# A change to a kernel

A Trainium2 kernel in raw Bass. Each change is traced through the code before it is run; then its result is given, and at the end why.

## The inputs

From the reference program:

~~~python
kernel_name = 'mk_xattn_ffn_d1_seqx_r4_265d83'
~~~

The reference program's inputs, by name, type and shape:

~~~text
x: float32 [16, 128, 256]
ctx_1024: float32 [16, 128, 256]
L0_xattn_igate_kernel: float32 [768, 8]
L0_xattn_igate_bias: float32 [8]
L0_xattn_fgate_kernel: float32 [768, 8]
L0_xattn_fgate_bias: float32 [8]
L0_ffn_switch_w: float32 [256, 8]
L0_ffn_switch_b: float32 [8]
L0_ffn_w1: float32 [8, 256, 1024]
L0_ffn_b1: float32 [8, 1024]
L0_ffn_w2: float32 [8, 1024, 256]
L0_ffn_b2: float32 [8, 256]
~~~

## The kernel

This version passes the check below. Parts that the changes do not touch are left out, as marked.

~~~python
from contextlib import ExitStack
import concourse.bass as bass
from concourse import mybir
ALU = mybir.AluOpType
ACT = mybir.ActivationFunctionType
AX_X = mybir.AxisListType.X
F32 = mybir.dt.float32
F16 = mybir.dt.float16
BF16 = mybir.dt.bfloat16
I32 = mybir.dt.int32
U32 = mybir.dt.uint32
P = 128
NH = 8
HD = 32
G = P // HD
LN_EPS = 1e-5
MASKED = -1e30
TOKEN_SCALE = 2048.0
GW = 96
ds = bass.ds
def xattn_ffn_kernel(nc, x, ctx_in, ig_w, ig_b, fg_w, fg_b, sw_w, sw_b, w1, b1, w2, b2, out):
    B, S, D = x.shape
    E, _, F = w1.shape
    N = B * S
    KC = D // P
    FC = F // P
    NT = N // P
    TILES = NT + E - 1
    BH = B * NH
    TP = 24
    NOWHERE = 2 * N
    PAIRS = B // 2
    HALF = KC * F
    W1HI, W2HI, W1LO, W2LO = 0, HALF, 2 * HALF, 3 * HALF
    assert S == P and BH == P and KC == 2 and FC * D == HALF and E == PAIRS and E == NH
# ... lines 36 to 39 left out
    transposed_dram = nc.dram_tensor("transposed_dram", (B, P, 2 * D), F32, kind="Internal").ap()
# ... lines 41 to 43 left out
    with ExitStack() as stack:
        def sb(name, shape, dt=F32):
            return stack.enter_context(nc.sbuf_tensor(name, shape, dt))
        def sem(name):
            return stack.enter_context(nc.semaphore(name))
        psum = stack.enter_context(nc.psum_tensor("psum", [P, 8, 512], F32))
        weights = sb("weights", [P, E + 1, 4 * HALF], F16)
        rows = sb("rows", [P, B, D])
        ident = sb("ident", [P, P])
        ident16 = sb("ident16", [P, P], F16)
        identb = sb("identb", [P, P], BF16)
        upto = sb("upto", [P, P])
        before = sb("before", [P, P], BF16)
        ones32 = sb("ones32", [P, P])
        onesb = sb("onesb", [P, P], BF16)
        mask = sb("mask", [P, G, P], BF16)
        gates = sb("gates", [P, 2, BH])
        exp_negmax = sb("exp_negmax", [P, BH])
        logits = sb("logits", [P, B, E])
        gate_bias = sb("gate_bias", [P, 2, NH])
        router_bias = sb("router_bias", [P, E])
        router_w = sb("router_w", [P, KC, GW])
        b1_cols = sb("b1_cols", [P, E * FC])
        square_sums = sb("square_sums", [P, E, 2])
        partial_sums = sb("partial_sums", [P, 2])
        head_norm = sb("head_norm", [P, 2, NH])
        head_rms = sb("head_rms", [P, 2, NH])
        weight_scale = sb("weight_scale", [P, E, 2])
        eps_col = sb("eps_col", [P, 2])
        exponent = sb("exponent", [P, 2], I32)
        tile_expert = sb("tile_expert", [P, 32], I32)
        stat6 = sb("stat6", [P, 2, 6])
        moments = sb("moments", [P, 2, 2])
        WORDS = 9536
        shared = sb("shared", [P, WORDS])
        class Region:
            def __init__(self, at=0):
                self.at = at
            def __call__(self, shape, dt=F32):
# ... lines 83 to 85 left out
                words = n * (2 if dt in (F16, BF16) else 4) // 4
# ... lines 87 to 102 left out
        junk = r([HALF], F16)
# ... lines 104 to 118 left out
        magnitude, decayed, log1p, log_forget, cum, a_rows, run_max, rest, cum_max = (r([P]) for _ in range(9))
        r = Region()
        top, total, prob, position, smallest = (r([B]) for _ in range(5))
        diff, chance, key, onehot, place, totals_et, scan, inside, base_et, spare = (r([BH]) for _ in range(10))
        onehot_b = r([BH], BF16)
        zeros128 = r([P])
        expert_no = r([BH])
        tile_edge = r([P])
        tile_no = r([32, E])
# ... lines 128 to 136 stand in the diff
        spread = shared[:, r.at:r.at + B * 4 * TP // 2].bitcast(F16).rearrange("p (b v s) -> p b v s", b=B, v=4)
        r.at += B * 4 * TP // 2
        chosen = r([4 * TP])
        target_f = r([TP])
        gather_u = sb("gather_u", [P, TP], U32)
        scatter_u = sb("scatter_u", [P, TP], U32)
        probs = sb("probs", [P, TP])
        gather_now = sb("gather_now", [P, 4], U32)
        scatter_now = sb("scatter_now", [P, 4], U32)
        r = Region()
        tok16 = r([2, 2 * D], F16)
        tok_cols = r([2, 2 * KC * P], F16)
        hidden = r([2, FC * P])
        hid16 = r([2, 2 * FC * P], F16)
        y_tile = r([2, D])
        row_ring = r([4, D])
        b2_rows = r([E, D])
        gelu_scale = sb("gelu_scale", [P, E])
        hidden_scale = sb("hidden_scale", [P, E])
# ... lines 156 to 161 stand in the diff
        cum_ps, igt_ps, cmt_ps = psum[:, 5, 0:P], psum[:, 6, 0:P], psum[:, 7, 0:P]
        add_ps = [psum[:, 0, :], psum[:, 1, :]]
        score_ps = [psum[:, 2, :], psum[:, 3, :]]
        head_ps = [psum[:, 4, :], psum[:, 5, :]]
        ncols_ps = psum[:, 6, :]
# ... lines 167 to 173 stand in the diff
        tokc_ps = [psum[:, 4, 0:256].bitcast(F16), psum[:, 5, 0:256].bitcast(F16)]
        y_ps = [psum[:, 6, :], psum[:, 7, :]]
        gate_w_in = sem("gate_w_in")
# ... lines 177 to 179 left out
        b1_ready = sem("b1_ready")
# ... lines 181 to 200 left out
        vec2 = sem("vec2")
# ... lines 202 to 225 left out
        hi_ready = sem("hi_ready")
        lo_ready = sem("lo_ready")
        vec4 = sem("vec4")
# ... lines 229 to 234 stand in the diff
        route_ready = sem("route_ready")
        scales_ready = sem("scales_ready")
        x1_stored = sem("x1_stored")
# ... lines 238 to 254 left out
        def at(first, n):
            return slice(first, first + n) if isinstance(first, int) else ds(first, n)
# ... lines 257 to 266 left out
        def has(n, low, high):
            return not isinstance(n, int) or low <= n < high
        def peeled(eng, body, first, loop_first, loop_last, last):
            for i in range(first, loop_first):
                body(i)
            with eng.Fori(loop_first, loop_last) as i:
                body(i)
            for i in range(loop_last, last):
                body(i)
# ... lines 276 to 284 left out
        def in_fours(eng, body, first, stop, last):
            fours = (stop - first) // 4
            for s in range(first):
                body(s, s % 4)
            with eng.Fori(first // 4, first // 4 + fours) as i:
                for u in range(4):
                    body(4 * i + u, u)
            for s in range(first + 4 * fours, last):
                body(s, s % 4)
        class TileExperts:
# ... lines 295 to 297 left out
            def load(self, s, u):
                self.eng.reg_load(self.regs[u % 4], tile_expert[0:1, at(s, 1)])
                return self.of(u)
            def of(self, u):
                return self.eng.snap(self.regs[u % 4], min_val=0, max_val=E - 1)
# ... lines 303 to 305 left out
        def _(sp):
            def load(landed, source, i, q, target):
                if has(i, 1, PAIRS):
                    sp.wait_ge(landed[q], 16 * i)
                    sp.sem_inc(waited[2], 1)
                sp.dma_start(target, source[at(2 * i + q, 1)].rearrange("a s d -> (a s) d")).then_inc(landed[q], 16)
            def loads(i, m):
                for q in range(2):
                    if has(i, 0, PAIRS - 1):
                        load(x_in, x, i + 1, q, row(2 * (i + 1) + q, 0, D))
                    if has(i, 2, PAIRS):
# ... lines 317 to 325 stand in the diff
                    sp.wait_ge(landed, 16 * e)
                sp.dma_start(raw(e)[:, HALF * j:HALF * (j + 1)].rearrange("p (n d) -> p n d", n=n),
                             source[e]).then_inc(landed, 16)
            for q in range(2):
                load(x_in, x, 0, q, row(q, 0, D))
            in_twos(sp, loads, 2, PAIRS - 1, PAIRS)
            def qk_loads(i, q):
                b = 2 * i + q
                if has(i, 1, PAIRS):
                    sp.wait_ge(scores_done, KC * (b - 1))
                one = transposed_dram[at(b, 1)].rearrange("a p c -> (a p) c")
                for g in range(G):
                    sp.dma_start(q_diag[HD * g:HD * (g + 1), q, :].rearrange("p (k c) -> p k c", k=KC)[
                                     :, :, P * g:P * (g + 1)],
                                 one[HD * g:HD * (g + 1), 0:D].rearrange("p (k s) -> p k s", k=KC)
                                 ).then_inc(scores_in[q], 16)
                sp.dma_start(k_cols[:, q, :], one[:, D:2 * D]).then_inc(scores_in[q], 16)
# ... lines 343 to 355 left out
            def attention(i):
                early = isinstance(i, int) and i + 3 < E
                if early:
                    weight_load(i + 3, 0)
                if has(i, 1, PAIRS):
                    qk_loads(i, 0)
                    exponent_loads(i, 0)
                if has(i, 2, PAIRS + 1):
                    v_load(i - 1, 1)
                if early:
                    weight_load(i + 3, 1)
                if has(i, 1, PAIRS):
                    qk_loads(i, 1)
                    exponent_loads(i, 1)
                    v_load(i, 0)
                if has(i, 3, PAIRS + 3):
                    x1_store(i - 3)
                if has(i, 4, PAIRS + 4):
                    normed_store(i - 4)
# ... lines 375 to 390 left out
            sp.wait_ge(presets_ready, 1)
            for q in range(2):
                v_load(0, q)
# ... lines 394 to 406 stand in the diff
            attention(0)
            peeled(sp, attention, 1, 5, PAIRS, PAIRS + 4)
            sp.wait_ge(row_in[0], 16)
            sp.dma_start(b2_rows.rearrange("p e d -> p (e d)"),
                         b2.rearrange("e d -> (e d)").partition_broadcast(P)).then_inc(b2_in, 16)
            for q in range(2):
                sp.wait_ge(y_stored[q], 16 * ((TILES + 1 - q) // 2))
        @block.gpsimd
        def _(pool):
            chain = [0]
            def link(ins):
                chain[0] += 1
                ins.then_inc(pool_step, 1)
                pool.wait_ge(pool_step, chain[0])
# ... lines 421 to 423 left out
            nc.gpsimd.memset(ones32[:], 1.0)
# ... lines 425 to 428 left out
            nc.gpsimd.affine_select(out=upto[:], in_=ones32[:], compare_op=ALU.is_ge, fill=0.0, base=0,
# ... lines 430 to 446 left out
            def lo(e, h):
                pool.wait_ge(hi_ready, 2 * e + h + 1)
                if not (isinstance(e, int) and e == 0):
                    pool.wait_ge(lo_ready, 2 * e)
                nc.gpsimd.tensor_tensor(part(e, W1LO + HALF * h, HALF), raw(e)[:, HALF * h:HALF * (h + 1)],
                                        part(e, W1HI + HALF * h, HALF), ALU.subtract).then_inc(lo_ready, 1)
            def residual(j):
                by_head = heads.rearrange("p q (h d) -> p (q h) d", h=NH)
                pool.wait_ge(rms_ready, j + 1)
                nc.gpsimd.tensor_tensor(
                    by_head, by_head,
                    head_rms[:].rearrange("p q h -> p (q h)").unsqueeze(2).broadcast_to([P, 2 * NH, HD]),
                    ALU.mult).then_inc(heads_normed, 1)
                pool.wait_ge(heads_normed, j + 1)
                pool.sem_inc(waited[1], 1)
                two = rows[:, at(2 * j, 2), :]
                nc.gpsimd.tensor_tensor(two, two, heads, ALU.add).then_inc(x1_ready, 1)
            def attention(i):
# ... lines 465 to 473 stand in the diff
            nc.gpsimd.iota(tile_edge, pattern=[[0, E], [P, B]], base=0, channel_multiplier=0,
                           allow_small_or_imprecise_dtypes=True)
            nc.gpsimd.iota(tile_no, pattern=[[1, 32], [0, E]], base=0, channel_multiplier=0,
                           allow_small_or_imprecise_dtypes=True)
            nc.gpsimd.iota(place_no, pattern=[[1, P]], base=0, channel_multiplier=0,
                           allow_small_or_imprecise_dtypes=True)
            nc.gpsimd.iota(slot_no, pattern=[[1, TP]], base=0, channel_multiplier=0,
                           allow_small_or_imprecise_dtypes=True)
            nc.gpsimd.iota(values[:, :, 0], pattern=[[P, B]], base=1, channel_multiplier=1,
# ... lines 483 to 485 left out
            nc.gpsimd.tensor_tensor(spread, in_tile.unsqueeze(2).broadcast_to([P, B, 4, TP]),
                                    values.unsqueeze(3).broadcast_to([P, B, 4, TP]),
                                    ALU.mult).then_inc(spread_ready, 1)
# ... lines 489 to 493 left out
            def move_rows(s, u):
                if has(s, 0, TILES - 4):
# ... lines 496 to 498 left out
                if has(s, 4, TILES + 4):
                    pool.wait_ge(y_ready, s - 3)
                    pool.sem_inc(waited[1], 1)
                    pool.indirect_dma_start(out=out_f, out_offset=bass.IndirectOffsetOnAxis(
                        ap=scatter_now[:, u:u + 1], axis=0), in_=y_tile[:, u % 2, :], in_offset=None,
                        bounds_check=last_token, oob_is_err=False,
                        compute_op=ALU.add).then_inc(y_stored[u % 2], 16)
            pool.wait_ge(normed_stored, 16 * PAIRS)
            pool.wait_ge(x1_stored, 16 * PAIRS)
            pool.wait_ge(route_ready, 1)
            for s in range(4):
                gather(s, s, gather_u[:, s:s + 1])
            in_fours(pool, move_rows, 4, TILES - 4, TILES + 4)
        @block.scalar
        def _(act):
# ... lines 514 to 529 left out
            def columns(i):
                for q in range(2):
                    t = 2 * i + q
                    act.wait_ge(cols_done, t + 1)
                    if not (isinstance(i, int) and i == 0):
# ... lines 535 to 540 left out
            def squares(e, j):
                act.wait_ge((w1_in, w2_in)[j], 16 * (e + 1))
                if j == 0 and has(e, 1, E):
                    act.wait_ge(logits_done, e)
                if j == 1 or not (isinstance(e, int) and e == 0):
                    act.wait_ge(sq_done, 2 * e + j)
                nc.scalar.activation(junk, raw(e)[:, HALF * j:HALF * (j + 1)], ACT.Square,
                                     accum_out=partial_sums[:, j:j + 1]).then_inc(sq_done, 1)
            act.wait_ge(eps_ready, 1)
            norm_pair(0)
            act.dma_start(router_w[:, :, 0:E], sw_w.rearrange("(k p) e -> p k e", p=P)).then_inc(consts_in, 16)
            act.dma_start(b1_rows[0:E * FC, :], b1.rearrange("e (c p) -> (e c) p", p=P)).then_inc(consts_in, 16)
            act.dma_start(router_bias[:], sw_b.partition_broadcast(P)).then_inc(consts_in, 16)
# ... lines 554 to 565 stand in the diff
                for k in range(KC):
                    act.wait_ge(add_done, KC * b + k + 1)
                    if k == 0 and not (isinstance(b, int) and b < 2):
# ... lines 569 to 571 left out
            def hi(e, h):
                act.wait_ge(scaled, 2 * e + h + 1)
                if h == 0 and not (isinstance(e, int) and e == 0):
# ... lines 575 to 577 left out
            def attention(i):
                if has(i, 0, PAIRS):
                    decays(2 * i, 0)
                if has(i, 1, E + 1):
                    hi(i - 1, 0)
                if has(i, 4, PAIRS + 4):
                    act.wait_ge(ncols_done, i - 3)
                    if has(i, 5, PAIRS + 4):
                        act.wait_ge(logits_done, i)
                    nc.scalar.activation(normed_cols, ncols_ps, ACT.Copy).then_inc(ncols_ready, 1)
                if has(i, 0, E - 1):
                    squares(i + 1, 0)
                if has(i, 0, PAIRS):
                    decays(2 * i + 1, 1)
                if has(i, 1, E + 1):
                    hi(i - 1, 1)
                if has(i, 0, E - 1):
                    squares(i + 1, 1)
                if has(i, 1, PAIRS + 1):
                    act.wait_ge(rms_sums, i)
                    nc.scalar.activation(head_rms[:], head_rms[:], ACT.Ln, scale=1.0 / HD,
                                         bias=eps_col[:, 1:2]).then_inc(rms_ln_done, 1)
                    act.wait_ge(rms_ln_done, i)
                    nc.scalar.activation(head_rms[:], head_rms[:], ACT.Exp, scale=-0.5).then_inc(rms_ready, 1)
                if has(i, 2, PAIRS + 2):
                    rstd(i - 2 + PAIRS)
            peeled(act, attention, 0, 5, PAIRS - 1, PAIRS + 4)
            act.wait_ge(diff_ready, 1)
            nc.scalar.activation(chance, diff, ACT.Exp).then_inc(chance_ready, 1)
            experts = TileExperts(act)
            def gelu(s, q):
                e = experts.load(s, q)
                for c in range(FC):
                    if c % 4 == 0:
                        act.wait_ge(hidden_done[c // 4], s + 1)
                        if not (isinstance(s, int) and s < 2):
                            act.wait_ge(hid_ready[c // 4], s - 1)
                    ins = nc.scalar.activation(
                        hidden[:, q, P * c:P * (c + 1)], hidden_ps[q][c // 4][:, P * (c % 4):P * (c % 4 + 1)],
                        ACT.Gelu_apprx_tanh, bias=b1_cols[:, ds(e * FC + c, 1)], scale=gelu_scale[:, ds(e, 1)])
# ... lines 618 to 623 stand in the diff
            pe.wait_ge(ident_ready, 1)
            def turn(i, m, q):
                t = 2 * i + q
# ... lines 627 to 637 left out
            def gate(i, q):
                t = 2 * i + q
                pe.wait_ge(cols_ready, t + 1)
                if not (isinstance(t, int) and t < 2):
# ... lines 642 to 646 left out
            def gates_pair(i, m):
# ... lines 648 to 651 left out
                if has(i, 0, 1) and isinstance(i, int):
# ... lines 653 to 657 left out
            nc.tensor.transpose(b1_ps[:, 0:E * FC], b1_rows[0:E * FC, :],
                                ident[0:E * FC, 0:E * FC]).then_inc(b1_done, 1)
            pe.wait_ge(presets_ready, 1)
            pe.wait_ge(log_forget_ready, 1)
            nc.tensor.matmul(cum_ps, log_forget, upto[:], start=True, stop=True)
# ... lines 663 to 668 stand in the diff
                                        start=True, stop=True)
            def scores(i, q):
                b = 2 * i + q
                pe.wait_ge(scores_in[q], 16 * SCORE_DMAS * (i + 1))
                for k in range(KC):
                    if not (isinstance(b, int) and b == 0):
# ... lines 675 to 680 left out
                for k in range(KC):
                    if not (isinstance(b, int) and b == 0):
# ... lines 683 to 686 left out
            def values(i, q):
# ... lines 688 to 690 left out
                if not (isinstance(b, int) and b < 2):
# ... lines 692 to 699 left out
            def attention(i):
                if has(i, 0, E) or has(i, 5, PAIRS + 5):
                    if has(i, 1, PAIRS + 5):
                        pe.wait_ge(logits_read, i)
                    else:
                        pe.wait_ge(exp_negmax_ready, 1)
                if has(i, 5, PAIRS + 5):
                    pe.wait_ge(ncols_ready, i - 4)
                    for q in range(2):
                        for k in range(KC):
                            last = nc.tensor.matmul(
                                logit_ps[:, GW * q:GW * (q + 1)],
                                normed_cols[:, D * q + P * k:D * q + P * (k + 1)],
                                router_w[:, k, :], start=(k == 0), stop=(k == KC - 1))
                if has(i, 0, E):
                    last = sums(i)
                if has(i, 0, E) or has(i, 5, PAIRS + 5):
                    last.then_inc(logits_done, 1)
                if has(i, 4, PAIRS + 4):
                    pe.wait_ge(normed_ready, i - 3)
                    if has(i, 5, PAIRS + 4):
                        pe.wait_ge(ncols_ready, i - 4)
                    for q in range(2):
                        for k in range(KC):
                            last = nc.tensor.transpose(ncols_ps[:, D * q + P * k:D * q + P * (k + 1)],
                                                       normed[:, q, P * k:P * (k + 1)], ident[:])
                    last.then_inc(ncols_done, 1)
                if has(i, 0, PAIRS):
                    scores(i, 0)
                if has(i, 1, PAIRS + 1):
                    values(i - 1, 1)
                if has(i, 0, PAIRS):
                    scores(i, 1)
                    values(i, 0)
            peeled(pe, attention, 0, 5, PAIRS, PAIRS + 5)
# ... lines 735 to 742 stand in the diff
                for b in range(B // 2 * h, B // 2 * (h + 1)):
                    last = nc.tensor.matmul(chosen_ps, at_place[:, b, :], spread[:, b, :, :].rearrange("p v s -> p (v s)"),
                                            start=(b == 0), stop=(b == B - 1))
            last.then_inc(chosen_done, 1)
            pe.wait_ge(route_ready, 1)
            pe.wait_ge(lo_ready, 2 * E)
            def turn_tokens(s, q):
                pe.wait_ge(tok_ready, s + 1)
                if not (isinstance(s, int) and s < 2):
# ... lines 752 to 757 left out
            def up(s, q, e, c):
                if c == 0:
                    pe.wait_ge(tokc_ready, s + 1)
                    if not (isinstance(s, int) and s < 2):
# ... lines 762 to 773 left out
            def down(s, q, e, c):
                if c == 0 and not (isinstance(s, int) and s < 2):
# ... lines 776 to 779 left out
                for j, out_, w in ((0, y_ps[q], both[:, 1::2, D * c:D * (c + 1)]),
                                   (1, y_ps[q][:, 0:D], both[:, 1, D * c:D * (c + 1)]))[::-1 if c == FC - 1 else 1]:
                    last = nc.tensor.matmul(out_, hid16[:, q, FC * P * j + P * c:FC * P * j + P * (c + 1)], w,
                                            start=(c == 0 and j == 0), stop=(c == FC - 1 and j == 0))
                if c % 4 == 3:
                    last.then_inc(down_done[c // 4], 1)
            experts = TileExperts(pe)
# ... lines 787 to 793 stand in the diff
                    if has(s, 0, TILES):
# ... lines 795 to 804 stand in the diff
            def link(sem_, ins):
                steps[sem_.name] = steps.get(sem_.name, 0) + 1
                ins.then_inc(sem_, 1)
                dve.wait_ge(sem_, steps[sem_.name])
            nc.vector.memset(router_w[:, :, E:], 0.0)
            nc.vector.memset(gate_w[:, :, 2 * NH:], 0.0)
            def gate_weights():
# ... lines 812 to 814 left out
                nc.vector.tensor_tensor(gate_w[:, KC:2 * KC, 0:2 * NH],
                                        gate_raw[:, 1, :].rearrange("p (k h) -> p k h", k=KC),
                                        gate_raw[:, 2, :].rearrange("p (k h) -> p k h", k=KC),
                                        ALU.add).then_inc(gate_w_ready, 1)
            def read_gates(i):
                for q in range(2):
                    t = 2 * i + q
                    dve.wait_ge(gates_done, t + 1)
                    nc.vector.tensor_tensor(gates[:, :, at(NH * t, NH)],
                                            gates_ps[q][:, 0:2 * NH].rearrange("p (j h) -> p j h", j=2),
                                            gate_bias[:], ALU.add).then_inc(gates_read, 1)
            def norm_pair(i):
                if has(i, 1, PAIRS + 1):
                    dve.wait_ge(rstd_ready, i)
                    for q in range(2):
# ... lines 830 to 832 left out
                        nc.vector.tensor_scalar(xn_tile[:, q, :], row(t, 0, D), moments[:, q, 0:1],
                                                moments[:, q, 1:2], ALU.subtract, ALU.mult).then_inc(xn_ready, 1)
# ... lines 835 to 854 left out
            peeled(dve, norm_pair, 2, 2, PAIRS, PAIRS + 2)
            dve.wait_ge(gates_read, B)
            nc.vector.scalar_tensor_tensor(magnitude, gates[:, 1, :], -1.0, gates[:, 1, :], ALU.mult,
# ... lines 858 to 862 left out
            link(vec2, nc.vector.tensor_copy(cum, cum_ps))
            link(vec2, nc.vector.tensor_tensor(a_rows, igt_ps, cum, ALU.subtract))
            link(vec2, nc.vector.tensor_tensor_scan(run_max, a_rows, a_rows, -3.0e38, ALU.max, ALU.max))
            nc.vector.tensor_tensor(cum_max, cum, run_max, ALU.add).then_inc(cum_max_ready, 1)
            for parts, source, sign, ready in ((neg_parts, run_max, -1.0, neg_ready), (a_parts, a_rows, 1.0, a_ready)):
                link(vec2, nc.vector.tensor_scalar(parts[:, 0, :], source, sign, None, ALU.mult))
                link(vec2, nc.vector.scalar_tensor_tensor(rest, source, sign, parts[:, 0, :],
                                                          ALU.mult, ALU.subtract))
# ... lines 871 to 876 stand in the diff
                for k in range(KC):
                    dve.wait_ge(decay_ready, KC * b + k + 1)
                    dve.wait_ge(scores_done, KC * b + k + 1)
                    half = decay[:, q, G * P * k:G * P * (k + 1)]
                    nc.vector.scalar_tensor_tensor(half, score_ps[k], HD ** -0.5, half, ALU.mult,
                                                   ALU.mult).then_inc(product_ready, 1)
            def after_heads(j):
# ... lines 884 to 888 left out
                def divide():
                    dve.wait_ge(heads_done, 2 * j + 2)
                    for sign in (-1.0, 1.0):
                        for q in range(2):
                            sums = head_ps[q][:, ROW_SUM:ROW_SUM + 2 * NH:2]
                            other = exp_negmax[:, at(NH * (2 * j + q), NH)] if sign < 0 else head_norm[:, q, :]
                            ins = nc.vector.scalar_tensor_tensor(head_norm[:, q, :], sums, sign, other,
                                                                 ALU.mult, ALU.max)
                        chain(ins)
                    chain(nc.vector.tensor_scalar(head_norm[:], head_norm[:], 1e-6, None, ALU.add))
                    chain(nc.vector.reciprocal(head_norm[:], head_norm[:]))
                    if not (isinstance(j, int) and j == 0):
                        dve.wait_ge(x1_ready, j)
                    for q in range(2):
                        ins = nc.vector.tensor_tensor(
                            heads[:, q, :].rearrange("p (h d) -> p h d", h=NH),
                            head_ps[q][:, 0:D].rearrange("p (h d) -> p h d", h=NH),
                            head_norm[:, q, :].unsqueeze(2).broadcast_to([P, NH, HD]), ALU.mult)
                    ins.then_inc(heads_scaled, 1)
                def sum_squares():
                    dve.wait_ge(heads_scaled, j + 1)
                    both = heads.rearrange("p q d -> p (q d)")
                    chain(nc.vector.tensor_tensor(squared, both, both, ALU.mult))
                    nc.vector.tensor_reduce(head_rms[:].rearrange("p q h -> p (q h)"),
                                            squared.rearrange("p (h d) -> p h d", d=HD), AX_X,
                                            ALU.add).then_inc(rms_sums, 1)
                return divide, sum_squares
            def stats_x1(j):
                if not (isinstance(j, int) and j == 0):
# ... lines 918 to 929 left out
            def norm_x1(j):
                dve.wait_ge(rstd_ready, PAIRS + j + 1)
                if not (isinstance(j, int) and j == 0):
                    dve.wait_ge(ncols_done, j)
                    dve.wait_ge(normed_stored, 16 * j)
                for q in range(2):
                    ins = nc.vector.tensor_scalar(normed[:, q, :], row(2 * j + q, 0, D), moments[:, q, 0:1],
                                                  moments[:, q, 1:2], ALU.subtract, ALU.mult)
                ins.then_inc(normed_ready, 1)
            def attention(i):
                if has(i, 0, PAIRS):
                    products(2 * i, 0)
                divide = sum_squares = lambda: None
                if has(i, 1, PAIRS + 1):
                    divide, sum_squares = after_heads(i - 1)
                if has(i, 3, PAIRS + 3):
                    norm_x1(i - 3)
                if has(i, 2, PAIRS + 2):
                    stats_x1(i - 2)
                if has(i, 0, E) or has(i, 5, PAIRS + 5):
                    dve.wait_ge(logits_done, i + 1)
                if has(i, 5, PAIRS + 5):
                    ins = nc.vector.tensor_tensor(
                        logits[:, at(2 * (i - 5), 2), :],
                        logit_ps[:, 0:2 * GW].rearrange("p (q e) -> p q e", q=2)[:, :, 0:E],
                        router_bias[:].unsqueeze(1).broadcast_to([P, 2, E]), ALU.add)
                if has(i, 0, E):
                    nc.vector.tensor_copy(square_sums[:, at(i, 1), :].rearrange("p a j -> p (a j)"),
                                          logit_ps[:, SUMS:SUMS + 2])
                    ins = nc.vector.tensor_scalar(exponent[:], logit_ps[:, SUMS:SUMS + 2].bitcast(I32), 24, None,
                                                  ALU.logical_shift_right)
                if has(i, 0, E) or has(i, 5, PAIRS + 5):
                    ins.then_inc(logits_read, 1)
                if has(i, 0, E):
                    dve.wait_ge(logits_read, i + 1)
                    scale = weight_scale[:, at(i, 1), :].rearrange("p a j -> p (a j)")
                    nc.vector.tensor_scalar(scale.bitcast(I32), exponent[:], -float(1 << 23), float(204 << 23),
                                            ALU.mult, ALU.add).then_inc(scale_ready, 1)
                divide()
                if has(i, 0, PAIRS):
                    products(2 * i + 1, 1)
                sum_squares()
                if has(i, 0, E):
                    dve.wait_ge(scale_ready, i + 1)
# ... lines 974 to 980 stand in the diff
            link(vec4, nc.vector.tensor_reduce(top, logits[:], AX_X, ALU.max))
            nc.vector.tensor_tensor(by_tile(diff), logits[:], wide(top), ALU.subtract).then_inc(diff_ready, 1)
            dve.wait_ge(diff_ready, 1)
            dve.wait_ge(numbers_ready, 1)
            link(vec4, nc.vector.tensor_scalar(key, diff, 0.0, float(E), ALU.is_lt, ALU.mult))
            link(vec4, nc.vector.tensor_tensor(key, key, expert_no, ALU.add))
            link(vec4, nc.vector.tensor_reduce(smallest, by_tile(key), AX_X, ALU.min))
# ... lines 988 to 990 left out
            link(vec4, nc.vector.tensor_reduce(total, by_tile(chance), AX_X, ALU.add))
            link(vec4, nc.vector.reciprocal(prob, total))
            link(vec4, nc.vector.tensor_copy(values[:, :, 1], prob))
# ... lines 994 to 1017 stand in the diff
            nc.vector.memset(zeros128, 0.0)
            link(vec4, nc.vector.tensor_copy(by_expert(totals_et), by_tile(total_ps).rearrange("p b e -> p e b")))
            link(vec4, nc.vector.tensor_tensor_scan(scan, totals_et, zeros128, 0.0, ALU.add, ALU.add))
            link(vec4, nc.vector.tensor_tensor(inside, scan, totals_et, ALU.subtract))
            link(vec4, nc.vector.tensor_tensor(counts, by_expert(scan)[:, :, B - 1], by_expert(inside)[:, :, 0],
                                               ALU.subtract))
            link(vec4, nc.vector.tensor_tensor(by_expert(spare), by_expert(tile_edge), wide_e(counts), ALU.is_lt))
            link(vec4, nc.vector.tensor_reduce(run_tiles, by_expert(spare), AX_X, ALU.add))
            link(vec4, nc.vector.tensor_tensor_scan(run_end, run_tiles, zeros128[:, 0:E], 0.0, ALU.add, ALU.add))
            link(vec4, nc.vector.tensor_tensor(run_start, run_end, run_tiles, ALU.subtract))
            link(vec4, nc.vector.tensor_scalar(run_start, run_start, float(P), None, ALU.mult))
            link(vec4, nc.vector.tensor_tensor(run_start, run_start, by_expert(inside)[:, :, 0], ALU.subtract))
            link(vec4, nc.vector.tensor_tensor(by_expert(base_et), by_expert(inside), wide_e(run_start), ALU.add))
            link(vec4, nc.vector.tensor_tensor(by_tile(place), by_tile(rank_ps),
                                               by_expert(base_et).rearrange("p e b -> p b e"), ALU.add))
            link(vec4, nc.vector.tensor_tensor(place, place, onehot, ALU.mult))
            link(vec4, nc.vector.tensor_reduce(position, by_tile(place), AX_X, ALU.add))
# ... lines 1035 to 1049 stand in the diff
            link(vec4, nc.vector.tensor_reduce(tile_expert_f, slot_cmp, AX_X, ALU.add))
            nc.vector.tensor_scalar(tile_expert[:], tile_expert_f, float(E - 1), None, ALU.min)
            dve.wait_ge(chosen_done, 1)
            link(vec4, nc.vector.tensor_copy(chosen, chosen_ps))
            number = chosen[:, 0:TP]
            nc.vector.tensor_scalar(gather_u[:], number, -1.0, 0.0, ALU.add, ALU.max).then_inc(route_ready, 1)
            link(vec4, nc.vector.tensor_scalar(target_f, number, 0.5, float(NOWHERE), ALU.is_lt, ALU.mult))
            link(vec4, nc.vector.scalar_tensor_tensor(target_f, number, -1.0, target_f, ALU.add, ALU.add))
# ... lines 1058 to 1064 stand in the diff
                q = u % 2
                dve.wait_ge(row_in[u], 4 * (s - u) + 16)
                if not (isinstance(s, int) and s < 2):
                    dve.wait_ge(tokc_done, s - 1)
                nc.vector.tensor_scalar(tok16[:, q, 0:D], row_ring[:, u, :], TOKEN_SCALE, None,
                                        ALU.mult).then_inc(tok_step, 1)
                if has(s, 0, TILES - 4):
                    nc.vector.tensor_copy(gather_now[:, u:u + 1], gather_u[:, at(s + 4, 1)])
                dve.wait_ge(tok_step, s + 1)
                nc.vector.scalar_tensor_tensor(tok16[:, q, D:2 * D], row_ring[:, u, :], TOKEN_SCALE,
                                               tok16[:, q, 0:D], ALU.mult, ALU.subtract).then_inc(tok_ready, 1)
            def token_cols(s, q):
                dve.wait_ge(tokc_done, s + 1)
                if not (isinstance(s, int) and s < 2):
                    dve.wait_ge(hidden_done[1], s - 1)
                nc.vector.tensor_copy(tok_cols[:, q, :], tokc_ps[q]).then_inc(tokc_ready, 1)
            def split_hidden(s, q, e, h):
                dve.wait_ge(gelu_ready[h], s + 1)
                if not (isinstance(s, int) and s < 2):
                    dve.wait_ge(down_done[h], s - 1)
                a, b = FC * P // 2 * h, FC * P // 2 * (h + 1)
                nc.vector.tensor_scalar(hid16[:, q, a:b], hidden[:, q, a:b], hidden_scale[:, ds(e, 1)], None,
                                        ALU.mult).then_inc(hid_step[h], 1)
                dve.wait_ge(hid_step[h], s + 1)
                nc.vector.scalar_tensor_tensor(hid16[:, q, FC * P + a:FC * P + b], hidden[:, q, a:b],
                                               hidden_scale[:, ds(e, 1)], hid16[:, q, a:b],
                                               ALU.mult, ALU.subtract).then_inc(hid_ready[h], 1)
            def finish(s, u, e):
                q = u % 2
                dve.wait_ge(down_done[1], s + 1)
                if not (isinstance(s, int) and s < 2):
                    dve.wait_ge(y_stored[q], 16 * (s // 2))
                nc.vector.scalar_tensor_tensor(y_tile[:, q, :], y_ps[q][:, D:], y_scale[:, ds(e, 1)],
                                               b2_rows[:, ds(e, 1), :].rearrange("p a d -> p (a d)"),
                                               ALU.mult, ALU.add).then_inc(y_step[0], 1)
                nc.vector.tensor_copy(scatter_now[:, u:u + 1], scatter_u[:, at(s, 1)])
                dve.wait_ge(y_step[0], s + 1)
                nc.vector.scalar_tensor_tensor(y_tile[:, q, :], y_ps[q][:, 0:D], y_scale[:, ds(e, 1)],
                                               y_tile[:, q, :], ALU.mult, ALU.add).then_inc(y_step[1], 1)
                dve.wait_ge(y_step[1], s + 1)
                nc.vector.tensor_scalar(y_tile[:, q, :], y_tile[:, q, :], probs[:, at(s, 1)], None,
                                        ALU.mult).then_inc(y_ready, 1)
            experts = TileExperts(dve)
            def ffn(s, u):
                q = u % 2
                if has(s, 3, TILES + 3):
                    finish(s - 3, (u - 3) % 4, experts.of(u - 3))
                if has(s, 1, TILES + 1):
                    split_hidden(s - 1, 1 - q, experts.of(u - 1), 1)
                if has(s, 0, TILES - 2):
                    tokens(s + 2, (u + 2) % 4)
                if has(s, 0, TILES - 1):
                    token_cols(s + 1, 1 - q)
                if has(s, 0, TILES):
                    split_hidden(s, q, experts.load(s, u), 0)
# ... lines 1120 to 1123 left out
            in_fours(dve, ffn, 4, TILES - 6, TILES + 3)
# ... lines 1125 to 1146 left out
~~~

## The check

Each version is built for the chip and then run in the instruction-level simulator with its race detector on. The run must end, and the outputs must be finite and agree with the reference within bounds. A version can fail by a data race, a semaphore race, a deadlock, NaN or inf, wrong values, a read of memory that it has not written, or a refusal by the build. The simulator fills memory that was never written with NaN and refuses most reads of bytes that still belong to an earlier tile. The race detector takes semaphore waits and drains, with what follows from them, as order. Queue order serves between TensorE's matmuls and transposes, except in the row-tile case below; on another engine it does not order a compute instruction's write after an earlier compute instruction's read, whatever the distance. It also counts as data races, when nothing orders them, two engines on one PSUM bank and 32-partition quadrant, reads included; two matmuls from different row tiles of one tiling mode into one bank and quadrant; and two Pool instructions in which different Q7 cores both read or both write the same 16 partitions, the cores being counted from each operand's start partition. A wait on an engine's compute instruction covers its earlier compute instructions. Most reads of SBUF or PSUM bytes last written under another tensor's name are refused, padding included.

## Change 1, to the kernel above

~~~diff
--- before.py
+++ after.py
@@ -128,9 +128,10 @@
         slot_cmp = r([32, E])
         tile_expert_f = r([32])
         counts, run_tiles, run_end, run_start = (r([E]) for _ in range(4))
-        tile_f, place_f = r([B]), r([B])
+        tile_f = r([B])
+        tile16, place16 = r([B], F16), r([B], F16)
         position_i = r([B], I32)
-        place_no, slot_no = r([P]), r([TP])
+        place_no, slot_no = r([P], F16), r([TP], F16)
         values = r([B, 4], F16)
         in_tile = r([B, TP], F16)
         at_place = r([B, P], F16)
@@ -156,6 +157,7 @@
         y_scale = sb("y_scale", [P, E])
         scale_tmp = sb("scale_tmp", [P, 4, E])
         b1_partial = sb("b1_partial", [P, E])
+        b1_sums = sb("b1_sums", [P, E])
         cols_ps = [psum[:, 0, :], psum[:, 1, :]]
         gates_ps = [psum[:, 2, :], psum[:, 3, :]]
         b1_ps = psum[:, 4, :]
@@ -167,7 +169,7 @@
         logit_ps = psum[:, 7, :]
         ROW_SUM = 384
         SUMS = 448
-        b1sum_ps = psum[:, 5, 0:E]
+        b1sum_ps = psum[:, 3, 0:E]
         rank_ps, total_ps = psum[:, 0, 0:P], psum[:, 1, 0:P]
         chosen_ps = psum[:, 2, 0:4 * TP]
         hidden_ps = [[psum[:, 0, :], psum[:, 1, :]], [psum[:, 2, :], psum[:, 3, :]]]
@@ -229,6 +231,7 @@
         diff_ready, chance_ready = sem("diff_ready"), sem("chance_ready")
         onehot_ready, ranks_done = sem("onehot_ready"), sem("ranks_done")
         b1_partial_ready, b1_summed = sem("b1_partial_ready"), sem("b1_summed")
+        b1_sums_ready = sem("b1_sums_ready")
         numbers_ready = sem("numbers_ready")
         in_tile_ready, spread_ready = sem("in_tile_ready"), sem("spread_ready")
         at_place_ready, chosen_done = sem("at_place_ready"), sem("chosen_done")
@@ -317,9 +320,10 @@
                         sp.wait_ge(cols_done, 2 * i + q - 3)
                         sp.sem_inc(waited[2], 1)
                     load(ctx_landed, ctx_in, i, q, ctx_tile(m, q))
-                if isinstance(i, int) and i < 2:
-                    weight_load(i, 0)
-                    weight_load(i, 1)
+                early = {0: 0, 1: 1, PAIRS - 1: 2}
+                if isinstance(i, int) and i in early:
+                    weight_load(early[i], 0)
+                    weight_load(early[i], 1)
             def weight_load(e, j):
                 landed, source, n = ((w1_in, w1_v, KC), (w2_in, w2_v, FC))[j]
                 if e > 0:
@@ -394,13 +398,11 @@
             for q in range(2):
                 sp.wait_ge(cols_stored[q], 16 * PAIRS)
             qk_loads(0, 0)
-            qk_loads(0, 1)
-            weight_load(2, 0)
-            weight_load(2, 1)
             sp.wait_ge(neg_ready, 1)
             sp.dma_start(negmax_dram.rearrange("m r i -> r m i"), neg_parts).then_inc(parts_stored, 16)
             sp.wait_ge(a_ready, 1)
             sp.dma_start(decay_dram, a_parts).then_inc(parts_stored, 16)
+            qk_loads(0, 1)
             sp.wait_ge(parts_stored, 32)
             for q in range(2):
                 exponent_loads(0, q)
@@ -465,9 +467,11 @@
                 if has(i, 2, PAIRS + 2):
                     residual(i - 2)
                 if has(i, 1, E + 1):
-                    for h in range(2):
-                        lo(i - 1, h)
+                    lo(i - 1, 0)
+                    if has(i, 1, E):
+                        lo(i - 1, 1)
             peeled(pool, attention, 1, 2, PAIRS, PAIRS + 2)
+            lo(E - 1, 1)
             pool.wait_ge(heads_done, B)
             nc.gpsimd.iota(expert_no, pattern=[[0, B], [1, E]], base=0, channel_multiplier=0,
                            allow_small_or_imprecise_dtypes=True)
@@ -554,12 +558,12 @@
             peeled(act, norm_pair, 1, 2, PAIRS, PAIRS + 1)
             act.wait_ge(b1_done, 1)
             nc.scalar.activation(b1_cols[:], b1_ps[:, 0:E * FC], ACT.Copy).then_inc(b1_ready, 1)
-            squares(0, 0)
-            squares(0, 1)
             act.wait_ge(magnitude_ready, 1)
             nc.scalar.activation(decayed, magnitude, ACT.Exp).then_inc(act2, 1)
             act.wait_ge(act2, 1)
             nc.scalar.activation(log1p, decayed, ACT.Ln, bias=1.0).then_inc(act2, 1)
+            squares(0, 0)
+            squares(0, 1)
             act.wait_ge(cum_max_turned, 1)
             nc.scalar.activation(exp_negmax[:], cmt_ps, ACT.Exp, scale=-1.0).then_inc(exp_negmax_ready, 1)
             def decays(b, q):
@@ -618,6 +622,7 @@
                     if c % 4 == 3:
                         ins.then_inc(gelu_ready[c // 4], 1)
             act.wait_ge(scales_ready, 1)
+            act.wait_ge(route_ready, 1)
             in_fours(act, lambda s, u: gelu(s, u % 2), 4, TILES, TILES)
         @block.tensor
         def _(pe):
@@ -663,6 +668,9 @@
             nc.tensor.transpose(igt_ps, gates[:, 0, :], ident[:]).then_inc(gates_turned, 1)
             pe.wait_ge(cum_max_ready, 1)
             nc.tensor.transpose(cmt_ps, cum_max, ident[:]).then_inc(cum_max_turned, 1)
+            pe.wait_ge(b1_partial_ready, 1)
+            nc.tensor.matmul(b1sum_ps, ones32[:], b1_partial[:], start=True, stop=True).then_inc(b1_summed, 1)
+            pe.wait_ge(b1_sums_ready, 1)
             def sums(e):
                 pe.wait_ge(sq_done, 2 * (e + 1))
                 return nc.tensor.matmul(logit_ps[:, SUMS:SUMS + 2], ones32[:], partial_sums[:],
@@ -735,8 +743,6 @@
             pe.wait_ge(onehot_ready, 1)
             nc.tensor.matmul(rank_ps, before[:], onehot_b, start=True, stop=True)
             nc.tensor.matmul(total_ps, onesb[:], onehot_b, start=True, stop=True).then_inc(ranks_done, 1)
-            pe.wait_ge(b1_partial_ready, 1)
-            nc.tensor.matmul(b1sum_ps, ones32[:], b1_partial[:], start=True, stop=True).then_inc(b1_summed, 1)
             pe.wait_ge(spread_ready, 1)
             for h in range(2):
                 pe.wait_ge(at_place_ready, h + 1)
@@ -787,7 +793,7 @@
             def ffn(s, u):
                 q = u % 2
                 if has(s, 0, TILES):
-                    e_up = experts.load(s, u)
+                    e_up = experts.of(u)
                 if has(s, 2, TILES + 2):
                     e_down = experts.of(u - 2)
                 for c in range(FC):
@@ -795,10 +801,12 @@
                         up(s, q, e_up, c)
                     if c == FC // 2 and has(s, 0, TILES - 1):
                         turn_tokens(s + 1, 1 - q)
+                        experts.load(s + 1, u + 1)
                     if has(s, 2, TILES + 2):
                         down(s - 2, q, e_down, c)
             turn_tokens(0, 0)
-            in_fours(pe, ffn, 4, TILES, TILES + 2)
+            experts.load(0, 0)
+            in_fours(pe, ffn, 4, TILES - 1, TILES + 2)
         @block.vector
         def _(dve):
             steps = {}
@@ -871,6 +879,12 @@
                 link(vec2, nc.vector.tensor_copy(parts[:, 1, :], rest))
                 nc.vector.tensor_tensor(parts[:, 2, :], rest, parts[:, 1, :], ALU.subtract).then_inc(ready, 1)
                 dve.wait_ge(ready, 1)
+            dve.wait_ge(b1_ready, 1)
+            link(vec2, nc.vector.tensor_tensor(rest[:, 0:E * FC], b1_cols[:], b1_cols[:], ALU.mult))
+            nc.vector.tensor_reduce(b1_partial[:], rest[:, 0:E * FC].rearrange("p (e c) -> p e c", e=E), AX_X,
+                                    ALU.add).then_inc(b1_partial_ready, 1)
+            dve.wait_ge(b1_summed, 1)
+            nc.vector.tensor_copy(b1_sums[:], b1sum_ps).then_inc(b1_sums_ready, 1)
             dve.wait_ge(consts_in, 16 * SMALL_LOADS)
             POST = 5
             def products(b, q):
@@ -974,7 +988,24 @@
                     for j in range(2):
                         words = raw(i)[:, HALF * j:HALF * (j + 1)]
                         nc.vector.tensor_scalar(words, words, scale[:, j:j + 1], None, ALU.mult).then_inc(scaled, 1)
-            peeled(dve, attention, 0, 5, PAIRS, PAIRS + 5)
+            def scales():
+                dve.wait_ge(b1_sums_ready, 1)
+                bound, bits, inverse = scale_tmp[:, 0, :], scale_tmp[:, 1, :].bitcast(I32), scale_tmp[:, 2, :]
+                link(vec4, nc.vector.tensor_scalar(bound, square_sums[:, :, 0], 256.0, None, ALU.mult))
+                link(vec4, nc.vector.tensor_tensor(bound, b1_sums[:], bound, ALU.add))
+                link(vec4, nc.vector.tensor_scalar(bound, bound, 2.0, None, ALU.mult))
+                link(vec4, nc.vector.tensor_scalar(bits, bound.bitcast(I32), 24, None, ALU.logical_shift_right))
+                link(vec4, nc.vector.tensor_scalar(hidden_scale[:].bitcast(I32), bits, -float(1 << 23), float(204 << 23),
+                                                   ALU.mult, ALU.add))
+                link(vec4, nc.vector.reciprocal(inverse, weight_scale[:, :, 0]))
+                link(vec4, nc.vector.tensor_scalar(gelu_scale[:], inverse, 1.0 / TOKEN_SCALE, None, ALU.mult))
+                link(vec4, nc.vector.reciprocal(inverse, hidden_scale[:]))
+                link(vec4, nc.vector.reciprocal(bound, weight_scale[:, :, 1]))
+                nc.vector.tensor_tensor(y_scale[:], inverse, bound, ALU.mult).then_inc(scales_ready, 1)
+            peeled(dve, attention, 0, 5, PAIRS, PAIRS + 3)
+            scales()
+            for i in range(PAIRS + 3, PAIRS + 5):
+                attention(i)
             dve.wait_ge(logits_read, PAIRS + 5)
             by_tile = lambda v: v.rearrange("p (b e) -> p b e", e=E)
             wide = lambda v: v.unsqueeze(2).broadcast_to([P, B, E])
@@ -994,24 +1025,6 @@
             link(vec4, nc.vector.tensor_tensor(prob, prob, values[:, :, 1], ALU.subtract))
             link(vec4, nc.vector.tensor_copy(values[:, :, 2], prob))
             nc.vector.tensor_tensor(values[:, :, 3], prob, values[:, :, 2], ALU.subtract)
-            dve.wait_ge(b1_ready, 1)
-            link(vec4, nc.vector.tensor_tensor(spare[:, 0:E * FC], b1_cols[:], b1_cols[:], ALU.mult))
-            nc.vector.tensor_reduce(b1_partial[:], spare[:, 0:E * FC].rearrange("p (e c) -> p e c", e=E), AX_X,
-                                    ALU.add).then_inc(b1_partial_ready, 1)
-            def scales():
-                dve.wait_ge(b1_summed, 1)
-                bound, bits, inverse = scale_tmp[:, 0, :], scale_tmp[:, 1, :].bitcast(I32), scale_tmp[:, 2, :]
-                link(vec4, nc.vector.tensor_scalar(bound, square_sums[:, :, 0], 256.0, None, ALU.mult))
-                link(vec4, nc.vector.tensor_tensor(bound, b1sum_ps, bound, ALU.add))
-                link(vec4, nc.vector.tensor_scalar(bound, bound, 2.0, None, ALU.mult))
-                link(vec4, nc.vector.tensor_scalar(bits, bound.bitcast(I32), 24, None, ALU.logical_shift_right))
-                link(vec4, nc.vector.tensor_scalar(hidden_scale[:].bitcast(I32), bits, -float(1 << 23), float(204 << 23),
-                                                   ALU.mult, ALU.add))
-                link(vec4, nc.vector.reciprocal(inverse, weight_scale[:, :, 0]))
-                link(vec4, nc.vector.tensor_scalar(gelu_scale[:], inverse, 1.0 / TOKEN_SCALE, None, ALU.mult))
-                link(vec4, nc.vector.reciprocal(inverse, hidden_scale[:]))
-                link(vec4, nc.vector.reciprocal(bound, weight_scale[:, :, 1]))
-                nc.vector.tensor_tensor(y_scale[:], inverse, bound, ALU.mult).then_inc(scales_ready, 1)
             by_expert = lambda v: v.rearrange("p (e b) -> p e b", e=E)
             wide_e = lambda v: v.unsqueeze(2).broadcast_to([P, E, B])
             dve.wait_ge(ranks_done, 1)
@@ -1035,15 +1048,16 @@
             link(vec4, nc.vector.tensor_copy(position_i, position))
             link(vec4, nc.vector.tensor_scalar(position_i, position_i, P.bit_length() - 1, None,
                                                ALU.logical_shift_right))
+            nc.vector.tensor_copy(tile16, position_i)
             link(vec4, nc.vector.tensor_copy(tile_f, position_i))
             nc.vector.tensor_tensor(in_tile, slot_no.unsqueeze(1).broadcast_to([P, B, TP]),
-                                    tile_f.unsqueeze(2).broadcast_to([P, B, TP]),
+                                    tile16.unsqueeze(2).broadcast_to([P, B, TP]),
                                     ALU.is_equal).then_inc(in_tile_ready, 1)
-            link(vec4, nc.vector.scalar_tensor_tensor(place_f, tile_f, -float(P), position, ALU.mult, ALU.add))
+            link(vec4, nc.vector.scalar_tensor_tensor(place16, tile_f, -float(P), position, ALU.mult, ALU.add))
             for h in range(2):
                 half = slice(B // 2 * h, B // 2 * (h + 1))
                 nc.vector.tensor_tensor(at_place[:, half, :], place_no.unsqueeze(1).broadcast_to([P, B // 2, P]),
-                                        place_f[:, half].unsqueeze(2).broadcast_to([P, B // 2, P]),
+                                        place16[:, half].unsqueeze(2).broadcast_to([P, B // 2, P]),
                                         ALU.is_equal).then_inc(at_place_ready, 1)
             link(vec4, nc.vector.tensor_tensor(slot_cmp, run_end.unsqueeze(1).broadcast_to([P, 32, E]), tile_no,
                                                ALU.is_le))
@@ -1058,7 +1072,6 @@
             nc.vector.tensor_copy(scatter_u[:], target_f)
             link(vec4, nc.vector.tensor_reduce(probs[:], chosen[:, TP:].rearrange("p (v s) -> p s v", v=3), AX_X,
                                                ALU.add))
-            scales()
             dve.wait_ge(route_ready, 1)
             dve.wait_ge(scales_ready, 1)
             def tokens(s, u):
~~~

### Trace

1. Hunks in order:
 - Routing region: `place_f` becomes F16 `place16`, `tile16` is added, and `place_no` and `slot_no` become F16.
 - `b1_sums` is a new [P,E] SBUF tensor.
 - `b1sum_ps` moves from bank 5 to bank 3, and semaphore `b1_sums_ready` is new.
 - SP: `weight_load(2, *)` moves to `loads(PAIRS-1)`, and `qk_loads(0, 1)` moves behind the parts stores.
 - Pool: `lo(E-1, 1)` moves behind the loop.
 - ACT: `squares(0, *)` moves behind `log1p`, and a `route_ready` wait is added.
 - PE: the b1 matmul moves before attention, expert loads run one tile ahead, and the `in_fours` stop becomes TILES-1.
 - DVE: b1 squares move before attention using `rest`, `scales()` moves between attention 10 and 11, and the routing compare uses F16.

2. Sizes. BH=128 and E=8 give B=16 and PAIRS=8. D=256, FC=8, HALF=2048, E*FC=64, NT=16, TILES=23.

3. Space. Weights 147456, rows 16384 and shared 38144 bytes make 201984. The printed small tensors add 7800, and the new `b1_sums` adds 32, for 209816. About 208 KiB is usable, so about 3,000 remain. The growth is 32 bytes plus any padding. Unprinted `sb` calls cannot be added, but the previous version fitted with them.

4. Routing region offsets in words. The four [E] vectors end at 2384. `tile_f` ends at 2400, `tile16` at 2408, `place16` at 2416, `position_i` at 2432, `place_no` at 2496, `slot_no` at 2508, `values` at 2540, `in_tile` at 2732, `at_place` at 3756, `spread` at 4524, `chosen` at 4620 and `target_f` at 4644. All starts are word aligned. Could the shift bring an early writer onto live attention bytes? Pool's early iotas into `place_no`, `slot_no` and `values` covered 2432..2616 before and cover 2432..2540 now, a subset. Later writers only move down inside the old span.

5. F16 values. Slots 0..23 and places 0..127 are exact in F16, and VectorE computes in fp32 internally. `tile16` is copied from `position_i` after a linked shift. The following linked `tile_f` copy waits on `vec4`, and that wait covers the unlinked `tile16` copy before `in_tile` reads it. `place16` is linked. Both F16 iotas are on Pool, as is the existing F16 iota to `values`. The values are unchanged.

6. Bank 3. Earlier users are `gates_ps[1]`, written by PE and read by DVE in `read_gates`. The new matmul follows `pe.wait_ge(b1_partial_ready, 1)`, a later DVE instruction, so those reads are covered. The next writer is `score_ps[1]`, and PE has `pe.wait_ge(b1_sums_ready, 1)` first, set by the DVE copy out of the bank. PE cannot overtake that reader. `ones32` is behind `presets_ready`.

7. Does the b1 exchange deadlock? DVE waits `b1_ready`, which ACT gives before the magnitude work. PE reaches the matmul after `cum_max_ready`, which DVE gave before its parts loop. DVE then waits `b1_summed`, and PE waits `b1_sums_ready`. Nothing is circular.

8. `rest` reuse. `dve.wait_ge(ready, 1)` after `a_ready` covers the last read of `rest`. The square is linked, then reduced. Could another engine write those bytes now? `exponent_loads` starts once the parts are stored, possibly before the reduce. Its targets and the regions in lines 104-118 are left out; no printed line shows an overlap. ACT `decays` needs `add_done`, which PE raises in attention after `b1_sums_ready`, hence after the reduce.

9. SP weights. `in_twos` runs to PAIRS, and 7 should arrive as a Python int in its tail, so `i in early` picks load 2. Its waits are `w1_in` and `w2_in` at 32, met by loads 0 and 1, which need nothing from SP afterwards. `attention(0)` then loads 3 behind 48. Counts stay serial. The destination `raw(2)` is defined in left-out lines; whether an early buffer shares it is not shown.

10. `qk_loads(0, 1)` now waits for `neg_ready` and `a_ready`. Neither depends on q 1's columns in `q_diag`. `scores_in[1]` receives the same number of increments before `scores(0, 1)` needs them.

11. Pool `lo`. i=1..7 issue both halves (loop 2..7 symbolic, `has` true). i=8 issues `lo(7, 0)` and `residual(6)` only, i=9 issues `residual(7)`, then `lo(7, 1)`. `lo_ready` reaches 16, as `pe.wait_ge(lo_ready, 2 * E)` needs. `lo(7, 1)` waits `hi_ready` 16, which ACT gives at i=8. `residual(7)` needs `rms_ready` 8, also from ACT i=8, with no dependence on `lo(7, 1)`.

12. ACT squares. `squares(0, 1)` waits `sq_done` 1, and `sums(0)` waits 2. `junk` could already coincide in time with DVE's magnitude before; its place rests on left-out lines, and no printed line shows an overlap from the later placement. `log1p` no longer waits for weights.

13. `scales()` early. It follows attention 10. `square_sums` and `weight_scale` for e=7 were written at i=7 with waits `logits_read` 8 and `scale_ready` 8. `b1_sums` is waited for, and every step is linked but the last, which raises `scales_ready`. It no longer touches PSUM. The old `scales()` removal drops no needed wait: `probs` stays linked and `scales_ready` is still awaited.

14. ACT reads `tile_expert` by `experts.load` before any `hidden_done` wait. Is it written? Previously late `scales_ready` implied it. The new `act.wait_ge(route_ready, 1)` is raised by the `gather_u` write, after the `tile_expert` write on DVE, so it is covered. Gelu writes `hidden` only after `hidden_done`, which needs DVE's `tokens`, behind all route work.

15. PE experts. `load(0, 0)` follows `route_ready`. At s, register u is used for up, u+2 for down, and u+1 is loaded: all distinct mod 4. s=3 loads register 0 for s=4. The loop has (22-4)//4=4 trips, s 4..19, and s=19 loads tile 20 into register 0. Tail: s=20 loads 21, s=21 loads 22 into register 2, and s=22 loads none and uses register 2. Down at s=23 uses register 1 (tile 21), and at s=24 register 2 (tile 22). `snap` is taken anew after each load. Snaps per step are three, as on DVE.

16. Removed b1 matmul near `ranks_done`: `values[:, :, 3]`, now without the following link, is covered for later DVE-signalled readers by subsequent `vec4` waits before `in_tile_ready`. Pool's exact wait line is left out.

17. No fault appears in the printed lines. The riskiest accesses are the bank 3 sum, closed by `pe.wait_ge(b1_sums_ready, 1)`, and ACT's `tile_expert` read, closed by the added `route_ready` wait. The residual risk is unseen aliasing of `rest` or `raw(2)`. The forecast is a pass.

Verdict before the run: it passes the check (chance of passing: 82 in 100).

### Result

The version passed the check.

## Why change 1 passed

A near version read memory that it had not written, or went out of bounds:

~~~text
RuntimeError: Attempt to read data for sbuf tensor tile_expert (id: 30) accessed memory that's uninitialized
~~~

From that version to this one:

~~~diff
--- before.py
+++ after.py
@@ -321,8 +321,8 @@
                         sp.sem_inc(waited[2], 1)
                     load(ctx_landed, ctx_in, i, q, ctx_tile(m, q))
-                if isinstance(i, int) and i in (0, 1, PAIRS - 1):
-                    i = min(i, 2)
-                    weight_load(i, 0)
-                    weight_load(i, 1)
+                early = {0: 0, 1: 1, PAIRS - 1: 2}
+                if isinstance(i, int) and i in early:
+                    weight_load(early[i], 0)
+                    weight_load(early[i], 1)
             def weight_load(e, j):
                 landed, source, n = ((w1_in, w1_v, KC), (w2_in, w2_v, FC))[j]
@@ -623,4 +623,5 @@
                         ins.then_inc(gelu_ready[c // 4], 1)
             act.wait_ge(scales_ready, 1)
+            act.wait_ge(route_ready, 1)
             in_fours(act, lambda s, u: gelu(s, u % 2), 4, TILES, TILES)
         @block.tensor
~~~

The change could most easily have broken at ACT's first `experts.load`, which reads `tile_expert`. Previously `scales()` ran after the routing work, so `scales_ready` implied a written `tile_expert`. Now `scales()` follows DVE attention 10, before attention 11 and 12 and all routing, so `scales_ready` says nothing about that tensor.

The added `act.wait_ge(route_ready, 1)` restores the order. DVE writes `tile_expert[:]`, then makes the linked copy to `chosen`. The `gather_u` write that raises `route_ready` comes after that wait.

The near version lacked this line, and its run stopped on an uninitialized read of `tile_expert`. The message names no engine. ACT is the one that fits: PE's first load stands behind `pe.wait_ge(route_ready, 1)`, and DVE's printed loads behind its own `dve.wait_ge(route_ready, 1)`. The other difference between the two versions yields the same weight numbers 0, 1 and 2, and cannot cause this message.

The deciding rule comes from the check and its message: a wait covers only what precedes the increment, and most reads of unwritten SBUF, such as this one of `tile_expert`, are refused in the simulator. The Trainium skill's "The Big Picture" page likewise says that engines run in parallel and synchronize only through semaphores.

The trace in hindsight. The forecast was right. Step 14 decided it: it asked whether `tile_expert` is written once `scales_ready` comes early, and closed the question with the `route_ready` wait. The near run bears that out. The recount gives 209816 bytes, about 3,000 left, routing ending at word 4644, `lo_ready` 16, and PE loop trips s 4 to 19.

Steps 8 and 9 rested on left-out lines for aliasing of `rest` and `raw(2)`, step 12 on the unprinted place of `junk`, and step 16 on Pool's unprinted wait. The simulator pass settles these for the check only; nothing was run on a chip.

To carry over. When the block that raises a semaphore moves earlier, list every reader on other engines behind that semaphore and check that each tensor it reads is still written before the increment, or has its own later wait, as `tile_expert` has with `route_ready`.
